# A change to a kernel

A Trainium2 kernel in raw Bass. Each change is traced through the code before it is run; then its result is given, and at the end why.

## The inputs

From the reference program:

~~~python
kernel_name = 'mk_adaln_d1_jaxref_r8_2aa181'
~~~

The reference program's inputs, by name, type and shape:

~~~text
L0_attn_x: float32 [8, 256, 512]
L0_attn_codes_attn: int32 [4, 512, 512]
L0_attn_scales_attn: float32 [4, 512, 8]
L0_attn_codes_gu: int32 [2, 1792, 512]
L0_attn_scales_gu: float32 [2, 1792, 8]
L0_attn_codes_down: int32 [512, 1792]
L0_attn_scales_down: float32 [512, 28]
L0_attn_lora_A_h: float32 [6, 16, 512]
L0_attn_lora_A_down: float32 [16, 1792]
L0_attn_lora_B_attn: float32 [4, 512, 16]
L0_attn_lora_B_gu: float32 [2, 1792, 16]
L0_attn_lora_B_down: float32 [512, 16]
L0_ffn_W_gate: float16 [1792, 512]
L0_ffn_W_up: float16 [1792, 512]
L0_ffn_W_down: float16 [512, 1792]
L0_c: float32 [8, 512]
L0_wmod: float32 [512, 3072]
~~~

## The kernel

This version passes the check below. Parts that the changes do not touch are left out, as marked.

~~~python
import concourse.bass as bass
from concourse import mybir
from contextlib import ExitStack
P = 128
NB, SEQ, H, I, R = 8, 256, 512, 1792, 16
T = NB * SEQ
KT = H // P
MT = I // P
TG, GT = 4, 512
TT = T // P
BLOCK = 64
UNIT = 12 * P
HALF = MT // 2
EPS = 1e-5
SHIFT = [-0.035814154893159866, -3.722414255142212, -0.4697154462337494, -3.2984719276428223,
         -1.0957497358322144, -2.6926143169403076, -1.9447404146194458]
OFFSET = [0.011445658281445503, 0.013174708932638168, 0.15736202895641327, 0.17014329135417938,
          0.338535875082016, 0.3751530349254608, 0.3761288821697235]
LEAD = 0.0039697647687094795
NF = len(SHIFT)
WS = 256.0
MS = 64.0
HS = 1.0 / 16.0
def adaln_kernel(nc, x, codes_attn, scales_attn, codes_gu, scales_gu, codes_down, scales_down,
                 lora_A_h, lora_A_down, lora_B_attn, lora_B_gu, lora_B_down,
                 W_gate, W_up, W_down, cond, wmod, gates_dram, out):
    f32, f16, i32 = mybir.dt.float32, mybir.dt.float16, mybir.dt.int32
# ... lines 28 to 32 left out
    with ctx:
        def sb(name, nbytes):
            return ctx.enter_context(nc.sbuf_tensor(name, [P, nbytes // 4], f32))
        def view(region, at, dt, n):
            size = 2 if dt == f16 else 4
            v = region[:, at // 4:(at + n * size) // 4]
            return v if dt == f32 else v.bitcast(dt)
        def sem(name):
            return ctx.enter_context(nc.semaphore(name))
        HID = sb("hidden_region", HALF * 2 * T * 2)
        X1 = sb("x1_region", TT * 2 * KT * P * 2)
        Z = sb("z_region", TT * H * 4)
        WD = sb("down_weights_region", MT * 2 * H * 2)
        DQ = sb("dequant_region", 5 * UNIT * 4)
        NAT = sb("natural_region", 2 * UNIT * 2)
# ... lines 48 to 63 stand in the diff
        z = view(Z, 0, f32, TT * H).rearrange("p (t n) -> p t n", t=TT)
        hid = view(HID, 0, f16, HALF * 2 * T).rearrange("p (m a n) -> p m a n", m=HALF, a=2)
        hid2 = view(HID, 0, f16, MT * 2 * GT).rearrange("p (m a n) -> p m a n", m=MT, a=2)
        WdT = view(WD, 0, f16, MT * 2 * H).rearrange("p (m a n) -> p m a n", m=MT, a=2)
# ... lines 68 to 70 left out
        acc = view(DQ, 3 * UNIT * 4, f32, 2 * UNIT).rearrange("p (s n) -> p s n", s=2)
        nat = view(NAT, 0, f16, 2 * UNIT).rearrange("p (a n) -> p a n", a=2)
        srow = view(SR, 0, f32, 2 * GT).rearrange("p (s n) -> p s n", s=2)
        A_gu = view(LSH, 0, f16, 2 * H)
        B_dn = view(LSH, 2 * H * 2, f16, H)
        codesZ = view(Z, 0, i32, 2 * UNIT).rearrange("p (s n) -> p s n", s=2)
        codesW = view(WD, 0, i32, 2 * UNIT).rearrange("p (s n) -> p s n", s=2)
        xin = view(Z, 2 * UNIT * 4, f32, 4 * 2 * H).rearrange("p (s j n) -> p s j n", s=4, j=2)
        hmod1 = view(Z, 2 * UNIT * 4 + 4 * 4096, f32, 2 * H).rearrange("p (k n) -> p k n", k=KT)
        WoT = view(HID, 32768, f16, 2 * 4 * H).rearrange("p (a o n) -> p a o n", a=2, o=4)
        M1T = view(HID, 40960, f16, 4 * 2 * H).rearrange("p (k a n) -> p k a n", k=4, a=2)
        qkvS = view(HID, 49152, f16, 2 * 2 * H).rearrange("p (s a n) -> p s a n", s=2, a=2)
        raw_sa = view(HID, 53248, f32, 128).rearrange("p (m t s) -> p m t s", m=4, t=4)
        raw_sg = view(HID, 53760, f32, 224).rearrange("p (g m s) -> p g m s", g=2, m=MT)
        raw_sd = view(HID, 54656, f32, 112).rearrange("p (t m s) -> p t m s", t=4, m=MT)
        sc_o = view(HID, 55104, f32, 32)
        sc_q = view(HID, 55232, f32, 96).rearrange("p (t m s) -> p t m s", t=4, m=3)
        rawA = view(HID, 0, f32, 6 * H + I)
        rawB = view(HID, 19456, f32, 48 * R).rearrange("p (t r) -> p t r", t=48)
        Bst = view(HID, 22528, f16, 48 * 96).rearrange("p (t c) -> p t c", t=48)
        A_at = view(WTR, 0, f16, 4 * H)
        B_at = view(WTR, 4096, f16, 4 * H)
        wm = view(X1, 0, f32, 2 * 4 * H).rearrange("p (s k n) -> p s k n", s=2, k=4)
        rows = view(X1, 16384, f32, 6 * H).rearrange("p (j n) -> p j n", j=6)
# ... lines 95 to 101 stand in the diff
        hmod2 = view(SR, 4096, f32, 2 * H).rearrange("p (k n) -> p k n", k=KT)
        ffn_nat = view(NAT, 0, f16, 2 * UNIT).rearrange("p (s n) -> p s n", s=2)
        F_gu = view(DQ, 0, f16, MT * 2 * H).rearrange("p (m g n) -> p m g n", m=MT, g=2)
        F_d = view(WD, 0, f16, MT * H).rearrange("p (m n) -> p m n", m=MT)
        orow = view(WTR, 0, f32, 2 * H).rearrange("p (s n) -> p s n", s=2)
        gateB = view(WTR, 4096, f32, 2 * H).rearrange("p (s n) -> p s n", s=2)
        bank = [ctx.enter_context(nc.psum_tensor(f"bank{i}", [P, 512], f32)) for i in range(8)]
        gate_bank, up_bank, prep_bank, out_bank = bank[0:2], bank[2:4], bank[4:6], bank[4:6]
        d_bank, ln_bank, fold_bank = bank[0:2], bank[6:8], bank[0:4]
        ffn_gu_bank = bank[2][:, :].bitcast(f16)
        ffn_d_bank = bank[3][:, 0:256].bitcast(f16)
        stack_clear, ident_ready, lora_b_in, lora_a_in, scales_in, cond_in = map(
# ... lines 114 to 129 stand in the diff
        g_done, u_done, silu_done, hid_mul, hid_hi, hid_lo = map(
            sem, ["g_done", "u_done", "silu_done", "hid_mul", "hid_hi", "hid_lo"])
        d_done, z_evac, y_step, x2_done, xg_in = map(
            sem, ["d_done", "z_evac", "y_step", "x2_done", "xg_in"])
        ffn_in = [sem("ffn_in0"), sem("ffn_in1")]
        ffn_T, ffn_gu_out, ffn_d_out = map(sem, ["ffn_T", "ffn_gu_out", "ffn_d_out"])
        gateb_in, o_done, o_mul, out_ready = map(sem, ["gateb_in", "o_done", "o_mul", "out_ready"])
        out_dma = [sem("out_dma0"), sem("out_dma1")]
        def wait(eng, s, value):
            if isinstance(value, int) and value <= 0:
# ... lines 140 to 145 stand in the diff
            def load_x(b):
                if b >= 4:
                    sp.wait_ge(ln_T, b - 3)
# ... lines 149 to 156 stand in the diff
                    src = codes_attn[3, 0:3 * P].rearrange("(t p) n -> p t n", p=P)
                elif q == 1:
                    src = codes_attn[3, 3 * P:4 * P].rearrange("(t p) n -> p t n", p=P)
                else:
                    src = codes_attn[0:3, (q - 2) * P:(q - 1) * P].rearrange("m p n -> p m n")
                n = 1 if q == 1 else 3
                sp.dma_start(codesZ[:, q % 2, 0:n * H].rearrange("p (t n) -> p t n", t=n), src)\
                    .then_inc(codes_in[q % 2], 16)
            def load_mlp(m, p, codes, first):
# ... lines 166 to 169 left out
                sp.dma_start(codes[:, p, 0:2 * H].rearrange("p (g n) -> p g n", g=2),
                             codes_gu[:, bass.ds(m * P, P)].rearrange("g p n -> p g n"))\
                    .then_inc(codes_in[p], 16)
                sp.dma_start(codes[:, p, 2 * H:3 * H].rearrange("p (t n) -> p t n", t=4),
                             codes_down[:, bass.ds(m * P, P)].rearrange("(t p) n -> p t n", p=P))\
                    .then_inc(codes_in[p], 16)
            def load_wmod(n, j):
                if n >= 2:
                    sp.wait_ge(mod_done, n - 1)
                sp.dma_start(wm[:, n % 2], wmod[:, j * H:(j + 1) * H].rearrange("(k p) n -> p k n", p=P))\
# ... lines 180 to 195 stand in the diff
                         scales_down.rearrange("(t p) s -> p t s", p=P)).then_inc(scales_mlp_in, 16)
            load_x(2)
            load_x(3)
            load_attn(4)
            sp.wait_ge(clamp_step, 8)
            sp.dma_start(gates_dram[0], rows[0:NB, 2]).then_inc(gates_out, 16)
            sp.dma_start(gates_dram[1], rows[0:NB, 5]).then_inc(gates_out, 16)
# ... lines 203 to 233 left out
            def store(tg):
                for j in range(4):
                    sp.wait_ge(out_ready, 4 * tg + j + 1)
                    sp.dma_start(out_rows[bass.ds(tg * GT + j * P, P)], orow[:, j % 2]).then_inc(out_dma[j % 2], 16)
            sp.wait_ge(x2_done, TT)
# ... lines 239 to 241 left out
                load_gate(tg + 1)
            store(3)
            sp.wait_ge(out_dma[0], 16 * TT // 2)
            sp.wait_ge(out_dma[1], 16 * TT // 2)
# ... lines 246 to 251 stand in the diff
                               pattern=[[-1, P]], channel_multiplier=1).then_inc(ident_ready, 1)
            def low_a(dst, src):
                pool.tensor_tensor(dst, src, dst, ALU.subtract).then_inc(a_ready, 1)
            def ln_power(c, n):
                pool.wait_ge(ln_var, c + 1)
                pool.tensor_tensor(rstd[:, 0:n], varpe[:, 0:n], minus_half[:, 0:n], ALU.pow).then_inc(ln_rstd, 1)
            def ln_low(L, b, dst, hmod):
                pool.wait_ge(ln_hi, L + 1)
                view4 = dst[:, bass.ds(2 * b, 2)].rearrange("p j a k n -> p a k j n")
                pool.tensor_tensor(view4[:, 1], hmod.rearrange("p k (j n) -> p k j n", j=2), view4[:, 0],
                                   ALU.subtract).then_inc(ln_lo, 1)
            def natural_low(q, p, n):
                pool.wait_ge(nat_hi, q + 1)
                t = n // 3 if n == UNIT else 0
                for c in range(3):
# ... lines 267 to 272 stand in the diff
            def mlp_tile(m, p, slot, finish):
                for tg in range(TG):
                    hidden_low(4 * m + tg, tg % 2, hid[:, slot, :, tg * GT:(tg + 1) * GT])
# ... lines 276 to 302 stand in the diff
            ln_low(6, 6, hT, hmod1)
            ln_low(7, 7, hT, hmod1)
            natural_low(Q0, 0, UNIT)
            with pool.Fori(0, 3) as i:
                mlp_tile(2 * i, 0, 2 * i, True)
                mlp_tile(2 * i + 1, 1, 2 * i + 1, True)
            mlp_tile(6, 0, 6, True)
# ... lines 310 to 320 left out
            with pool.Fori(0, TG) as tg:
                with pool.Fori(0, MT // 2) as i:
                    for s in range(2):
# ... lines 324 to 352 stand in the diff
                     else [0, 3, 4, 5, 6, 7][q])
                act.activation(nat[:, 0, 0:n], acc[:, p, 0:n], ACT.Copy).then_inc(nat_hi, 1)
            def stack(g, bk, n, dst):
                act.wait_ge(lora_T, g + 1)
                act.activation(dst, bk[0:96, 0:n * 64].bitcast(f16).rearrange("p (t n) -> p t n", t=n),
                               ACT.Copy).then_inc(lora_out, 1)
            def prep_high(j, bk, dst, src=None):
                act.wait_ge(prep_done, j + 1)
                act.activation(dst, bk[:, :] if src is None else src(bk), ACT.Copy).then_inc(prep_hi, 1)
# ... lines 362 to 373 left out
            def silu(n, s):
                act.wait_ge(g_done, n + 1)
                wait(act, hid_lo, n - 1)
                return act.activation(srow[:, s], gate_bank[s][:, :], ACT.Silu,
                                      scale=1.0 / WS)
            def hidden_high(n, s, dst):
                act.wait_ge(hid_mul, n + 1)
                act.activation(dst[:, 0], srow[:, s], ACT.Copy).then_inc(hid_hi, 1)
            act.wait_ge(codes_in[0], 16)
            for i in range(NF):
                square(0, 0, i, codesZ, UNIT)
                if i == 1:
# ... lines 386 to 423 stand in the diff
                    stack(3, bank[7], 6, loraM[0:96, 8:14, 0:128])
                if ot == 2:
                    stack(4, bank[6], 8, loraM[0:96, 0:8, 128:256])
                    stack(5, bank[7], 6, loraM[0:96, 8:14, 128:256])
                if ot == 3:
                    stack(6, bank[6], 4, B_dn[0:96].rearrange("p (t n) -> p t n", t=4))
# ... lines 430 to 437 stand in the diff
            def x1_high(tg, k):
                act.wait_ge(x1_done, 4 * tg + k + 1)
                act.activation(x1T[:, 4 * tg:4 * tg + 4, 0, k], bank[k % 2][:, :].rearrange("p (t n) -> p t n", t=4),
# ... lines 441 to 448 stand in the diff
            square(Q0, 0, 2, codesZ, UNIT)
            x1_high(0, 3)
            ln_modulate(4, 4, 0, hT, hmod1)
            x1_high(1, 0)
            square(Q0, 0, 3, codesZ, UNIT)
            x1_high(1, 1)
            ln_modulate(5, 5, 0, hT, hmod1)
            x1_high(1, 2)
# ... lines 457 to 462 stand in the diff
            ln_modulate(7, 7, 0, hT, hmod1)
            x1_high(2, 2)
            square(Q0, 0, 6, codesZ, UNIT)
# ... lines 466 to 473 stand in the diff
            prep_high(J0, prep_bank[0], WT[:, 0, 0, 0])
            square(Q1, 1, 2, codesZ, UNIT)
            x1_high(3, 3)
# ... lines 477 to 508 left out
            mlp_tile(0, 0, 0, True, True, codesZ)
            mlp_tile(1, 1, 1, True, True, codesZ)
            with act.Fori(1, 3) as i:
# ... lines 512 to 519 stand in the diff
                    act.activation(z[:, 2 * b + j], d_bank[j][:, :], ACT.Copy, scale=1.0 / (WS * HS))\
                        .then_inc(z_evac, 1)
            mlp_tile(7, 1, 0, True, True, codesW)
# ... lines 523 to 558 left out
        def _(dve):
            dve.memset(Bst[:, :, :], 0.0).then_inc(stack_clear, 1)
            K = LEAD * WS
            dve.wait_ge(scales_in, 16)
            dve.tensor_scalar(sc_o.rearrange("p (t s) -> p t s", t=4), raw_sa[:, 3], K, None, ALU.mult)
            dve.tensor_scalar(sc_q.rearrange("p t m s -> p m t s"), raw_sa[:, 0:3], K, None, ALU.mult)\
                .then_inc(scales_ready, 1)
            def linear(q, p, codes, scale, n):
                wait(dve, nat_lo, 3 * (q - 1))
                dve.scalar_tensor_tensor(acc[:, p, 0:n].rearrange("p (s c) -> p s c", c=BLOCK),
# ... lines 569 to 577 stand in the diff
                                         ALU.add, ALU.mult).then_inc(sq_used, 1)
            def prep_low(j, bk, dst, hi, src=None):
                dve.wait_ge(prep_hi, j + 1)
                dve.tensor_tensor(dst, bk[:, :] if src is None else src(bk), hi, ALU.subtract).then_inc(prep_evac, 1)
            def ln_statistics(c, tiles):
                n = len(tiles)
                for t in range(n):
                    last = dve.bn_stats(stats[:, t], tiles[t])
                last.then_inc(ln_stat, 1)
                dve.wait_ge(ln_stat, 2 * c + 1)
                for t in range(n):
                    last = dve.bn_aggr(moments[:, t], stats[:, t])
# ... lines 590 to 592 left out
            def ln_normalise(c, L, tiles, dst):
                dve.wait_ge(ln_rstd, c + 1)
                for t in range(len(tiles)):
                    last = dve.tensor_scalar(dst[t], tiles[t], moments[:, t, 0:1], rstd[:, t:t + 1],
                                             ALU.subtract, ALU.mult)
                    if t % 2:
                        last.then_inc(ln_xn, 1)
                dve.wait_ge(ln_xn, L + len(tiles) // 2)
            def x_tiles(c):
                return [xin[:, (2 * c + t // 2) % 4, t % 2] for t in range(4)]
            def ln_first(c):
                for b in (2 * c, 2 * c + 1):
                    dve.wait_ge(x_in[b % 4], 16 * (b // 4 + 1))
# ... lines 606 to 616 stand in the diff
                dve.scalar_tensor_tensor(clamp[0:NB, 1], g, -1.0, g, ALU.mult, ALU.max).then_inc(clamp_step, 1)
                dve.wait_ge(clamp_step, 4 * c + 2)
                dve.tensor_scalar(clamp[0:NB, 1], clamp[0:NB, 1], 0.25, None, ALU.max).then_inc(clamp_step, 1)
                dve.wait_ge(clamp_step, 4 * c + 3)
                dve.scalar_tensor_tensor(g, clamp[0:NB, 0], -1.0, clamp[0:NB, 1], ALU.add, ALU.mult)\
                    .then_inc(clamp_step, 1)
# ... lines 623 to 629 stand in the diff
            dve.tensor_copy(csT.rearrange("p k b -> p (k b)"), bank[7][:, 0:4 * NB]).then_inc(cs_ready, 1)
            product(0, 0, 1, UNIT)
            dve.wait_ge(lora_a_in, 16 * 7)
            dve.tensor_copy(A_at[0:96], rawA[0:96, 0:4 * H]).then_inc(a_hi, 1)
            dve.tensor_copy(A_gu[0:96], rawA[0:96, 4 * H:6 * H]).then_inc(a_hi, 1)
            dve.tensor_copy(loraM[0:96, :, 256:384], rawA[0:96, 6 * H:].rearrange("p (m n) -> p m n", m=MT))\
                .then_inc(a_hi, 1)
# ... lines 637 to 720 stand in the diff
            for k in range(KT):
# ... lines 722 to 729 stand in the diff
            prep_low(J0, prep_bank[0], WT[:, 0, 0, 1], WT[:, 0, 0, 0])
            product(Q1, 1, 1, UNIT)
            x1_low(3, 3)
# ... lines 733 to 818 left out
                    output(tg, j)
            group(0)
            with dve.Fori(1, TG) as tg:
# ... lines 822 to 828 stand in the diff
            last.then_inc(cs_T, 1)
            def lora_transpose(g, bk, t0, n):
# ... lines 831 to 840 stand in the diff
            def three_passes(dst, lhs, rhs, first, end):
                pe.matmul(dst, lhs[0], rhs[0], start=first, stop=False)
                pe.matmul(dst, lhs[0], rhs[1], start=False, stop=False)
                return pe.matmul(dst, lhs[1], rhs[0], start=False, stop=end)
            def prep(j, bk, blocks):
                wait(pe, prep_evac, j - 1)
                for c, (cols, rowf, colf) in enumerate(blocks):
                    dst = bk[:, c * P:(c + 1) * P]
                    pe.matmul(dst, nat[:, 0, cols], ident, start=True, stop=False)
                    pe.matmul(dst, nat[:, 1, cols], ident, start=False, stop=False)
                    last = pe.matmul(dst, rowf, colf, start=False, stop=True)
                last.then_inc(prep_done, 1)
            def prep_wo(q, t, ot):
                prep(ot, prep_bank[ot % 2],
                     [(slice(t * H + o * P, t * H + (o + 1) * P), A_at[0:96, 3 * H + o * P:3 * H + (o + 1) * P],
                       B_at[0:96, 3 * H + ot * P:3 * H + (ot + 1) * P]) for o in range(4)])
            def prep_qkv(ot):
                bk = prep_bank[ot % 2]
                pe.wait_ge(nat_lo, 3 * (3 + ot))
                pe.wait_ge(prep_evac, 3 + ot)
                for m in range(3):
                    pe.matmul(bk[:, :], ident, nat[:, 0, m * H:(m + 1) * H], start=(m == 0), stop=False)
                    pe.matmul(bk[:, :], ident, nat[:, 1, m * H:(m + 1) * H], start=False, stop=False)
                    last = pe.matmul(bk[:, :], B_at[0:96, m * H + ot * P:m * H + (ot + 1) * P],
                                     A_at[0:96, m * H:(m + 1) * H], start=False, stop=(m == 2))
                last.then_inc(prep_done, 1)
            def fold(ot):
# ... lines 868 to 877 stand in the diff
                for k in range(KT):
                    for j in range(2):
                        at = (k % 2) * SEQ + j * P
                        last = pe.transpose(ln_bank[k // 2][:, at:at + P], src[:, j, k * P:(k + 1) * P], identF)
                last.then_inc(ln_T, 1)
            pe.wait_ge(bst_ready, 1)
            pe.wait_ge(bst_hi, 2)
# ... lines 885 to 914 stand in the diff
                    lora_transpose(3, bank[7], 24, 6)
                elif ot == 2:
                    pe.wait_ge(lora_out, 4)
                    lora_transpose(4, bank[6], 30, 8)
                    lora_transpose(5, bank[7], 38, 6)
                else:
                    pe.wait_ge(lora_out, 6)
# ... lines 922 to 929 stand in the diff
            ln_transpose(3, xin[:, 3])
            def prep_mlp(m, p, t):
                j = J0 + 3 * m + t
                pe.wait_ge(nat_lo, 3 * (Q0 + m) + t + 1)
                lm = loraM[:, m]
                if t < 2:
                    blocks = [(slice(t * H + k * P, t * H + (k + 1) * P),
                               A_gu[0:96, t * H + k * P:t * H + (k + 1) * P], lm[0:96, t * P:(t + 1) * P])
                              for k in range(KT)]
                else:
                    blocks = [(slice(2 * H + o * P, 2 * H + (o + 1) * P), lm[0:96, 256:384],
# ... lines 941 to 1090 left out
~~~

## The check

Each version is built for the chip and then run in the instruction-level simulator with its race detector on. The run must end, and the outputs must be finite and agree with the reference within bounds. A version can fail by a data race, a semaphore race, a deadlock, NaN or inf, wrong values, a read of memory that it has not written, or a refusal by the build. The simulator fills memory that was never written with NaN and refuses most reads of bytes that still belong to an earlier tile.

## Change 1, to the kernel above

~~~diff
--- before.py
+++ after.py
@@ -48,16 +48,17 @@
         WTR = sb("weights_region", 2 * 2 * 2 * H * 2)
         SR = sb("scratch_region", 8192)
         LSH = sb("lora_shared_region", (2 * H + H) * 2)
-        CST = sb("constants_region", 512 + 256 + 256 + 512 + 1344 + 192)
+        CST = sb("constants_region", 512 + 3 * 256 + 512 + 1344 + 224)
         identF = view(CST, 0, f32, P)
         ident = view(CST, 512, f16, P)
         identS = view(CST, 768, f16, P)
-        modT = view(CST, 1024, f32, NB * 16).rearrange("p (b c) -> p b c", b=NB)
-        sc_gu = view(CST, 1536, f32, MT * 24).rearrange("p (m s) -> p m s", m=MT)
-        small = view(CST, 2880, f32, 48)
+        identK = view(CST, 1024, f16, P)
+        modT = view(CST, 1280, f32, NB * 16).rearrange("p (b c) -> p b c", b=NB)
+        sc_gu = view(CST, 1792, f32, MT * 24).rearrange("p (m s) -> p m s", m=MT)
+        small = view(CST, 3136, f32, 56)
         stats = small[:, 0:24].rearrange("p (t s) -> p t s", t=4)
         moments = small[:, 24:32].rearrange("p (t s) -> p t s", t=4)
-        varpe, rstd, minus_half = small[:, 32:36], small[:, 36:40], small[:, 40:44]
+        varpe, rstd, minus_half, offset0 = small[:, 32:36], small[:, 36:40], small[:, 40:44], small[:, 44:45]
         def acts(region):
             return view(region, 0, f16, TT * 2 * KT * P).rearrange("p (t a k n) -> p t a k n", t=TT, a=2, k=KT)
         hT, x1T, h2T = acts(HID), acts(X1), acts(X1)
@@ -95,7 +96,6 @@
         clamp = view(X1, 28672, f32, 2 * H).rearrange("p (s n) -> p s n", s=2)
         crow = view(SR, 4096, f32, H)
         csT = view(SR, 6144, f32, 4 * NB).rearrange("p (k b) -> p k b", k=4)
-        mrow = srow
         xr = view(WTR, 0, f32, 2 * H).rearrange("p (j n) -> p j n", j=2)
         gateA = view(WTR, 4096, f32, H)
         xn2 = view(SR, 0, f32, 2 * H).rearrange("p (j n) -> p j n", j=2)
@@ -114,16 +114,16 @@
             sem, ["stack_clear", "ident_ready", "lora_b_in", "lora_a_in", "scales_in", "cond_in"])
         bst_hi, bst_ready, lora_T, lora_out, a_hi, a_ready, scales_ready, scales_mlp_in = map(
             sem, ["bst_hi", "bst_ready", "lora_T", "lora_out", "a_hi", "a_ready", "scales_ready", "scales_mlp_in"])
-        silu_c, cs_T, cs_ready, mod_done, row_done, modT_T, modT_ready, clamp_step, gates_out = map(
-            sem, ["silu_c", "cs_T", "cs_ready", "mod_done", "row_done", "modT_T", "modT_ready",
+        silu_c, cs_T, cs_ready, mod_done, row_done, modT_ready, clamp_step, gates_out = map(
+            sem, ["silu_c", "cs_T", "cs_ready", "mod_done", "row_done", "modT_ready",
                   "clamp_step", "gates_out"])
         wmod_in = [sem("wmod_in0"), sem("wmod_in1")]
         codes_in = [sem("codes_in0"), sem("codes_in1")]
         x_in = [sem(f"x_in{s}") for s in range(4)]
-        sq_ready, lin_done, sq_used, chain, nat_hi, nat_lo = map(
-            sem, ["sq_ready", "lin_done", "sq_used", "chain", "nat_hi", "nat_lo"])
+        sq_ready, lead_sq, lead_sum, lead_done, lin_done, sq_used, nat_hi, nat_lo = map(
+            sem, ["sq_ready", "lead_sq", "lead_sum", "lead_done", "lin_done", "sq_used", "nat_hi", "nat_lo"])
         prep_done, prep_hi, prep_evac = map(sem, ["prep_done", "prep_hi", "prep_evac"])
-        fold_done, m_step, m_hi, m_lo = map(sem, ["fold_done", "m_step", "m_hi", "m_lo"])
+        fold_done, m_hi, m_lo = map(sem, ["fold_done", "m_hi", "m_lo"])
         ln_stat, ln_var, ln_rstd, ln_xn, ln_T, ln_mod, ln_hi, ln_lo = map(
             sem, ["ln_stat", "ln_var", "ln_rstd", "ln_xn", "ln_T", "ln_mod", "ln_hi", "ln_lo"])
         x1_done, x1_hi, x1_lo = map(sem, ["x1_done", "x1_hi", "x1_lo"])
@@ -140,6 +140,12 @@
                 return
             eng.wait_ge(s, value)
         Q0, J0 = 6, 8
+        LEADS = 7
+        def squares(q):
+            if isinstance(q, int) and q <= LEADS:
+                return NF * q - max(q - 1, 0)
+            return NF * q - LEADS
+        CODES_IN = [16, 16, 32, 32, 48, 48, 80, 80]
         block = ctx.enter_context(nc.Block())
         @block.sync
         def _(sp):
@@ -149,8 +155,11 @@
                 sp.dma_start(xin[:, b % 4], x_rows[b * SEQ:(b + 1) * SEQ].rearrange("(j p) n -> p j n", p=P))\
                     .then_inc(x_in[b % 4], 16)
             def slot_free(q):
-                wait(sp, sq_ready, 7 * (q - 1))
-                wait(sp, lin_done, q - 1)
+                if not isinstance(q, int):
+                    sp.wait_ge(sq_used, NF * (q - 1))
+                elif q >= 2:
+                    sp.wait_ge(sq_ready, squares(q - 1))
+                    sp.wait_ge(sq_used, NF * (q - 2) + 1)
             def load_attn(q):
                 slot_free(q)
                 if q == 0:
@@ -180,16 +189,27 @@
                     .then_inc(wmod_in[n % 2], 16)
             sp.dma_start(raw_sa, scales_attn.rearrange("m (t p) s -> p m t s", p=P)).then_inc(scales_in, 16)
             load_attn(0)
+            sp.dma_start(crow[0:NB], cond).then_inc(cond_in, 16)
+            sp.dma_start(rawB[:, 0:16].rearrange("p (m t) r -> p m t r", m=4),
+                         lora_B_attn.rearrange("m (t p) r -> p m t r", p=P)).then_inc(lora_b_in, 16)
+            sp.dma_start(rawB[:, 16:44].rearrange("p (g t) r -> p g t r", g=2),
+                         lora_B_gu.rearrange("g (t p) r -> p g t r", p=P)).then_inc(lora_b_in, 16)
+            sp.dma_start(rawB[:, 44:48], lora_B_down.rearrange("(t p) r -> p t r", p=P)).then_inc(lora_b_in, 16)
+            load_attn(1)
             load_wmod(0, 0)
+            for m in range(6):
+                sp.dma_start(rawA[0:96, m * H:(m + 1) * H], lora_A_h[m].unsqueeze(0).broadcast_to([6, R, H]))\
+                    .then_inc(lora_a_in, 16)
+            sp.dma_start(rawA[0:96, 6 * H:6 * H + I], lora_A_down.unsqueeze(0).broadcast_to([6, R, I]))\
+                .then_inc(lora_a_in, 16)
+            load_wmod(1, 1)
             load_x(0)
             load_x(1)
-            load_attn(1)
-            load_wmod(1, 1)
+            load_attn(2)
             load_wmod(2, 3)
-            load_attn(2)
             load_wmod(3, 4)
+            load_attn(3)
             load_wmod(4, 2)
-            load_attn(3)
             load_wmod(5, 5)
             sp.dma_start(raw_sg, scales_gu.rearrange("g (m p) s -> p g m s", p=P)).then_inc(scales_mlp_in, 16)
             sp.dma_start(raw_sd.rearrange("p t m s -> p t (m s)"),
@@ -246,6 +266,7 @@
         @block.gpsimd
         def _(pool):
             pool.memset(minus_half, -0.5)
+            pool.memset(offset0, OFFSET[0])
             pool.memset(identF, 0.0).then_inc(ident_ready, 1)
             pool.wait_ge(ident_ready, 1)
             pool.affine_select(out=identF, in_=identF, compare_op=ALU.not_equal, fill=1.0, base=0,
@@ -267,6 +288,14 @@
                     part = slice(c * t, (c + 1) * t) if t else slice(c * P, n if c == 2 else (c + 1) * P)
                     pool.tensor_tensor(nat[:, 1, part], acc[:, p, part], nat[:, 0, part], ALU.subtract)\
                         .then_inc(nat_lo, 1)
+            def lead(q, p, scale, n):
+                pool.wait_ge(lead_sq, q)
+                pool.tensor_tensor(acc[:, p, 0:n], acc[:, p, 0:n], offset0.broadcast_to([P, n]), ALU.add)\
+                    .then_inc(lead_sum, 1)
+                pool.wait_ge(lead_sum, q)
+                blocks = acc[:, p, 0:n].rearrange("p (s c) -> p s c", c=BLOCK)
+                pool.tensor_tensor(blocks, blocks, scale.unsqueeze(2).broadcast_to([P, n // BLOCK, BLOCK]),
+                                   ALU.mult).then_inc(lead_done, 1)
             def hidden_low(n, s, dst):
                 pool.wait_ge(hid_hi, n + 1)
                 pool.tensor_tensor(dst[:, 1], srow[:, s], dst[:, 0], ALU.subtract).then_inc(hid_lo, 1)
@@ -276,27 +305,34 @@
                     if finish and tg == 0:
                         natural_low(Q0 + m + 1, 1 - p, UNIT)
             grp = slice(32, 48)
-            ln_power(0, 4)
-            pool.wait_ge(ln_rstd, 1)
+            pool.wait_ge(scales_ready, 1)
+            lead(1, 1, sc_o[:, 24:32], H)
             pool.wait_ge(a_hi, 3)
+            pool.wait_ge(lead_done, 1)
             low_a(A_at[grp], rawA[grp, 0:4 * H])
-            pool.wait_ge(a_ready, 1)
-            natural_low(0, 0, UNIT)
-            pool.wait_ge(nat_lo, 3)
             low_a(A_gu[grp], rawA[grp, 4 * H:6 * H])
             low_a(loraM[grp, :, 256:384], rawA[grp, 6 * H:].rearrange("p (m n) -> p m n", m=MT))
             pool.wait_ge(a_ready, 3)
+            ln_power(0, 4)
+            natural_low(0, 0, UNIT)
+            lead(2, 0, sc_q[:, 0].rearrange("p m s -> p (m s)"), UNIT)
             natural_low(1, 1, H)
+            lead(3, 1, sc_q[:, 1].rearrange("p m s -> p (m s)"), UNIT)
             ln_low(0, 0, hT, hmod1)
             natural_low(2, 0, UNIT)
+            lead(4, 0, sc_q[:, 2].rearrange("p m s -> p (m s)"), UNIT)
             ln_low(1, 1, hT, hmod1)
-            for ot in range(1, 4):
-                natural_low(2 + ot, ot % 2, UNIT)
-                if ot == 3:
-                    ln_power(1, 4)
+            natural_low(3, 1, UNIT)
+            lead(5, 1, sc_q[:, 3].rearrange("p m s -> p (m s)"), UNIT)
+            natural_low(4, 0, UNIT)
+            pool.wait_ge(scales_ready, 2)
+            lead(6, 0, sc_gu[:, 0], UNIT)
+            natural_low(5, 1, UNIT)
+            ln_power(1, 4)
             ln_low(2, 2, hT, hmod1)
             ln_low(3, 3, hT, hmod1)
             ln_power(2, 4)
+            lead(7, 1, sc_gu[:, 1], UNIT)
             ln_low(4, 4, hT, hmod1)
             ln_power(3, 4)
             ln_low(5, 5, hT, hmod1)
@@ -324,29 +360,26 @@
                         hidden_low(4 * MT + tg * MT + 2 * i + s, s, hid2[:, 2 * i + s])
         @block.scalar
         def _(act):
-            act.dma_start(crow[0:NB], cond).then_inc(cond_in, 16)
-            act.dma_start(rawB[:, 0:16].rearrange("p (m t) r -> p m t r", m=4),
-                          lora_B_attn.rearrange("m (t p) r -> p m t r", p=P)).then_inc(lora_b_in, 16)
-            for m in range(6):
-                act.dma_start(rawA[0:96, m * H:(m + 1) * H], lora_A_h[m].unsqueeze(0).broadcast_to([6, R, H]))\
-                    .then_inc(lora_a_in, 16)
-            act.dma_start(rawB[:, 16:44].rearrange("p (g t) r -> p g t r", g=2),
-                          lora_B_gu.rearrange("g (t p) r -> p g t r", p=P)).then_inc(lora_b_in, 16)
-            act.dma_start(rawB[:, 44:48], lora_B_down.rearrange("(t p) r -> p t r", p=P)).then_inc(lora_b_in, 16)
-            act.dma_start(rawA[0:96, 6 * H:6 * H + I], lora_A_down.unsqueeze(0).broadcast_to([6, R, I]))\
-                .then_inc(lora_a_in, 16)
             act.wait_ge(ident_ready, 2)
             act.activation(ident, identF, ACT.Copy).then_inc(ident_ready, 1)
             act.activation(identS, identF, ACT.Copy, scale=WS * HS).then_inc(ident_ready, 1)
+            act.activation(identK, identF, ACT.Copy, scale=3.0 * WS / HS).then_inc(ident_ready, 1)
             act.wait_ge(cond_in, 16)
             act.activation(crow[0:NB], crow[0:NB], ACT.Silu).then_inc(silu_c, 1)
             def square(q, p, i, codes, n):
-                if i == 0:
+                if isinstance(q, int) and 0 < q <= LEADS and i <= 3:
+                    act.wait_ge(sq_used, NF * q + i - 3)
+                elif i == 0:
                     wait(act, sq_used, NF * q)
                 elif i >= 3:
                     act.wait_ge(sq_used, NF * q + i - 2)
                 act.activation(sq[:, i % 3, 0:n], codes[:, p, 0:n], ACT.Square, bias=SHIFT[i], scale=0.25)\
                     .then_inc(sq_ready, 1)
+            def lead_square(q, p, n):
+                act.wait_ge(codes_in[p], CODES_IN[q])
+                wait(act, nat_lo, 3 * (q - 1))
+                act.activation(acc[:, p, 0:n], codesZ[:, p, 0:n], ACT.Square, bias=SHIFT[0], scale=0.25)\
+                    .then_inc(lead_sq, 1)
             def natural_high(q, p, n):
                 act.wait_ge(sq_used, NF * (q + 1))
                 wait(act, prep_done, (J0 + 3 * (q - Q0)) if not isinstance(q, int) or q >= Q0
@@ -386,38 +419,39 @@
                     act.wait_ge(lora_b_in, 48)
                     act.wait_ge(stack_clear, 1)
                     act.activation(Bst[:, :, 0:R], rawB[:, :, :], ACT.Copy, scale=WS).then_inc(bst_hi, 1)
+                if i == 4:
+                    lead_square(1, 1, H)
                 if i == 2:
                     act.activation(Bst[:, :, 32:32 + R], rawB[:, :, :], ACT.Copy, scale=WS).then_inc(bst_hi, 1)
             stack(0, bank[0], 8, B_at[0:96, 0:1024].rearrange("p (t n) -> p t n", t=8))
             stack(1, bank[1], 8, B_at[0:96, 1024:2048].rearrange("p (t n) -> p t n", t=8))
-            act.wait_ge(codes_in[1], 16)
-            square(1, 1, 0, codesZ, H)
-            natural_high(0, 0, UNIT)
             for i in range(1, NF):
                 square(1, 1, i, codesZ, H)
-            act.wait_ge(codes_in[0], 16 * 2)
-            square(2, 0, 0, codesZ, UNIT)
-            for t in range(3):
-                prep_high(t, prep_bank[t % 2], WoT[:, 0, :, t * P:(t + 1) * P],
-                          lambda bk: bk[:, :].rearrange("p (o n) -> p o n", o=4))
-            natural_high(1, 1, H)
+                if i == 2:
+                    natural_high(0, 0, UNIT)
+            lead_square(2, 0, UNIT)
             for ot in range(4):
                 p = ot % 2
-                if ot > 0:
-                    act.wait_ge(codes_in[p], 16 * (ot // 2 + 2))
-                for i in range(1 if ot == 0 else 0, NF):
+                for i in range(1, NF):
                     square(2 + ot, p, i, codesZ, UNIT)
-                    if ot > 0 and i == 0:
+                    if ot == 0 and i < 4:
+                        prep_high(i - 1, prep_bank[(i - 1) % 2], WoT[:, 0, :, (i - 1) * P:i * P],
+                                  lambda bk: bk[:, :].rearrange("p (o n) -> p o n", o=4))
+                    if ot == 0 and i == 3:
+                        natural_high(1, 1, H)
+                    if ot > 0 and i == 1:
                         natural_high(1 + ot, 1 - p, UNIT)
-                    if ot == 1 and i == 1:
+                    if ot == 1 and i == 2:
                         ln_modulate(1, 1, 0, hT, hmod1)
-                    if i == 3 and ot == 0:
+                    if i == 4:
+                        lead_square(3 + ot, 1 - p, UNIT)
+                    if i == 5 and ot == 0:
                         prep_high(3, prep_bank[1], WoT[:, 0, :, 3 * P:4 * P],
                                   lambda bk: bk[:, :].rearrange("p (o n) -> p o n", o=4))
-                    elif i == 3:
+                    elif i == 4 and ot > 0:
                         prep_high(3 + ot, prep_bank[1 - p], qkvS[:, 1 - p, 0])
                 if ot == 0:
-                    act.wait_ge(modT_ready, 1)
+                    act.wait_ge(modT_ready, 4)
                     ln_modulate(0, 0, 0, hT, hmod1)
                 if ot == 1:
                     stack(2, bank[6], 8, loraM[0:96, 0:8, 0:128])
@@ -430,8 +464,9 @@
             natural_high(5, 1, UNIT)
             prep_high(7, prep_bank[1], qkvS[:, 1, 0])
             for ht in range(KT):
-                act.wait_ge(m_step, ht + 1)
-                act.activation(M1T[:, ht, 0], mrow[:, ht % 2], ACT.Copy).then_inc(m_hi, 1)
+                act.wait_ge(fold_done, ht + 1)
+                act.activation(M1T[:, ht, 0], fold_bank[ht][:, :], ACT.Copy, scale=MS / (3.0 * WS * WS))\
+                    .then_inc(m_hi, 1)
             ln_modulate(2, 2, 0, hT, hmod1)
             ln_modulate(3, 3, 0, hT, hmod1)
             act.wait_ge(gates_out, 32)
@@ -441,8 +476,6 @@
                                ACT.Copy, scale=1.0 / MS).then_inc(x1_hi, 1)
             Q1 = Q0 + 1
             x1_high(0, 0)
-            act.wait_ge(codes_in[0], 48 + 32)
-            square(Q0, 0, 0, codesZ, UNIT)
             x1_high(0, 1)
             square(Q0, 0, 1, codesZ, UNIT)
             x1_high(0, 2)
@@ -457,6 +490,7 @@
             square(Q0, 0, 4, codesZ, UNIT)
             x1_high(1, 3)
             ln_modulate(6, 6, 0, hT, hmod1)
+            lead_square(Q1, 1, UNIT)
             x1_high(2, 0)
             square(Q0, 0, 5, codesZ, UNIT)
             x1_high(2, 1)
@@ -466,8 +500,6 @@
             x1_high(2, 3)
             natural_high(Q0, 0, UNIT)
             x1_high(3, 0)
-            act.wait_ge(codes_in[1], 48 + 32)
-            square(Q1, 1, 0, codesZ, UNIT)
             x1_high(3, 1)
             square(Q1, 1, 1, codesZ, UNIT)
             x1_high(3, 2)
@@ -512,8 +544,8 @@
                 mlp_tile(2 * i, 0, 2 * i, True, True, codesZ)
                 mlp_tile(2 * i + 1, 1, 2 * i + 1, True, True, codesZ)
             mlp_tile(6, 0, 6, True, True, codesZ)
-            act.wait_ge(sq_ready, NF * (Q0 + 9))
-            act.wait_ge(lin_done, Q0 + 9)
+            act.wait_ge(sq_ready, squares(Q0 + 9))
+            act.wait_ge(lin_done, Q0 + 9 - LEADS)
             with act.Fori(0, NB) as b:
                 for j in range(2):
                     act.wait_ge(d_done, 2 * b + j + 1)
@@ -569,9 +601,15 @@
                                          codes[:, p, 0:n].rearrange("p (s c) -> p s c", c=BLOCK), -7.0,
                                          scale.unsqueeze(2).broadcast_to([P, n // BLOCK, BLOCK]),
                                          ALU.add, ALU.mult).then_inc(lin_done, 1)
-                dve.wait_ge(lin_done, q + 1)
+                dve.wait_ge(lin_done, q + 1 if isinstance(q, int) and q == 0 else q + 1 - LEADS)
             def product(q, p, i, n):
-                dve.wait_ge(sq_ready, NF * q + i + 1)
+                if i == 0 and isinstance(q, int) and 0 < q <= LEADS:
+                    dve.wait_ge(lead_done, q)
+                    dve.scalar_tensor_tensor(acc[:, p, 0:n], codesZ[:, p, 0:n], -7.0, acc[:, p, 0:n],
+                                             ALU.add, ALU.mult).then_inc(sq_used, 1)
+                    return
+                lead = 1 if isinstance(q, int) and 0 < q <= LEADS else 0
+                dve.wait_ge(sq_ready, squares(q) + i + 1 - lead)
                 if i > 0:
                     dve.wait_ge(sq_used, NF * q + i)
                 dve.scalar_tensor_tensor(acc[:, p, 0:n], sq[:, i % 3, 0:n], OFFSET[i], acc[:, p, 0:n],
@@ -606,11 +644,7 @@
                 ln_statistics(c, x_tiles(c))
             def mod_row(n, j):
                 dve.wait_ge(mod_done, n + 1)
-                src = ln_bank[n % 2][0:NB, :]
-                if j in (1, 4):
-                    dve.tensor_scalar(rows[0:NB, j], src, 1.0, None, ALU.add).then_inc(row_done, 1)
-                else:
-                    dve.tensor_copy(rows[0:NB, j], src).then_inc(row_done, 1)
+                dve.tensor_copy(rows[0:NB, j], ln_bank[n % 2][0:NB, :]).then_inc(row_done, 1)
             def clamp_gate(c, j):
                 g = rows[0:NB, j]
                 dve.tensor_scalar(clamp[0:NB, 0], g, 0.0, 2.0, ALU.is_ge, ALU.mult).then_inc(clamp_step, 1)
@@ -623,7 +657,7 @@
                 dve.wait_ge(clamp_step, 4 * c + 4)
             wo_view = lambda bk: bk[:, :].rearrange("p (o n) -> p o n", o=4)
             dve.wait_ge(scales_ready, 1)
-            dve.wait_ge(codes_in[0], 16)
+            dve.wait_ge(codes_in[0], CODES_IN[0])
             linear(0, 0, codesZ, sc_o[:, 0:24], UNIT)
             product(0, 0, 0, UNIT)
             dve.wait_ge(cs_T, 1)
@@ -637,84 +671,64 @@
             dve.wait_ge(bst_hi, 1)
             dve.scalar_tensor_tensor(Bst[:, :, 64:64 + R], rawB[:, :, :], WS, Bst[:, :, 0:R], ALU.mult, ALU.subtract)\
                 .then_inc(bst_ready, 1)
-            product(0, 0, 2, UNIT)
-            ln_first(0)
-            product(0, 0, 3, UNIT)
-            ln_normalise(0, 0, x_tiles(0), x_tiles(0))
-            mod_row(0, 0)
-            product(0, 0, 4, UNIT)
-            product(0, 0, 5, UNIT)
-            mod_row(1, 1)
-            product(0, 0, 6, UNIT)
-            dve.wait_ge(codes_in[1], 16)
-            linear(1, 1, codesZ, sc_o[:, 24:32], H)
+            for i in range(2, NF):
+                product(0, 0, i, UNIT)
             for i in range(NF):
                 product(1, 1, i, H)
-            mod_row(2, 3)
-            dve.wait_ge(codes_in[0], 16 * 2)
-            linear(2, 0, codesZ, sc_q[:, 0].rearrange("p m s -> p (m s)"), UNIT)
-            for t in range(3):
-                prep_low(t, prep_bank[t % 2], WoT[:, 1, :, t * P:(t + 1) * P], WoT[:, 0, :, t * P:(t + 1) * P], wo_view)
+            ln_first(0)
             for ot in range(4):
                 p = ot % 2
-                if ot > 0:
-                    dve.wait_ge(codes_in[p], 16 * (ot // 2 + 2))
-                    linear(2 + ot, p, codesZ, sc_q[:, ot].rearrange("p m s -> p (m s)"), UNIT)
                 for i in range(NF):
                     product(2 + ot, p, i, UNIT)
-                    if i == 1 and ot == 0:
-                        mod_row(3, 4)
+                    if ot == 0 and i in (0, 1, 2):
+                        prep_low(i, prep_bank[i % 2], WoT[:, 1, :, i * P:(i + 1) * P],
+                                 WoT[:, 0, :, i * P:(i + 1) * P], wo_view)
+                    if ot == 0 and i == 1:
+                        dve.wait_ge(mod_done, 4)
+                        src = bank[3][:, 0:NB * 16].rearrange("p (g h c b) -> p h g c b", g=2, h=2, b=NB)
+                        dst = modT.rearrange("p b (g h c) -> p h g c b", g=2, h=2)
+                        for g in range(2):
+                            dve.tensor_copy(dst[:, 0, g], src[:, 0, g]).then_inc(modT_ready, 1)
+                            dve.tensor_scalar(dst[:, 1, g], src[:, 1, g], 1.0, None, ALU.add).then_inc(modT_ready, 1)
+                    if ot == 0 and i == 2:
+                        ln_normalise(0, 0, x_tiles(0), x_tiles(0))
+                    if i == 3 and ot == 0:
+                        prep_low(3, prep_bank[1], WoT[:, 1, :, 3 * P:4 * P], WoT[:, 0, :, 3 * P:4 * P], wo_view)
+                    elif i == 3:
+                        prep_low(3 + ot, prep_bank[1 - p], qkvS[:, 1 - p, 1], qkvS[:, 1 - p, 0])
                     if i == 4 and ot == 0:
                         mod_row(4, 2)
                     if i == 5 and ot == 0:
                         mod_row(5, 5)
-                    if i == 5 and ot == 0:
-                        dve.wait_ge(modT_T, 1)
-                        dve.tensor_copy(modT, bank[3][:, 0:NB * 16].rearrange("p (c b) -> p b c", b=NB))\
-                            .then_inc(modT_ready, 1)
-                    if i == 3 and ot == 0:
-                        prep_low(3, prep_bank[1], WoT[:, 1, :, 3 * P:4 * P], WoT[:, 0, :, 3 * P:4 * P], wo_view)
-                    elif i == 3:
-                        prep_low(3 + ot, prep_bank[1 - p], qkvS[:, 1 - p, 1], qkvS[:, 1 - p, 0])
                 if ot == 1:
-                    dve.wait_ge(row_done, 6)
+                    dve.wait_ge(row_done, 2)
                     clamp_gate(0, 2)
                     clamp_gate(1, 5)
+                    dve.wait_ge(scales_mlp_in, 32)
+                    dve.tensor_scalar(sc_gu[:, :, 0:16].rearrange("p m (g s) -> p g m s", g=2), raw_sg, K, None,
+                                      ALU.mult)
+                    dve.tensor_scalar(sc_gu[:, :, 16:24].rearrange("p m (t s) -> p t m s", t=4), raw_sd, K, None,
+                                      ALU.mult).then_inc(scales_ready, 1)
             ln_first(1)
-            dve.wait_ge(scales_mlp_in, 32)
-            dve.tensor_scalar(sc_gu[:, :, 0:16].rearrange("p m (g s) -> p g m s", g=2), raw_sg, K, None, ALU.mult)
-            dve.tensor_scalar(sc_gu[:, :, 16:24].rearrange("p m (t s) -> p t m s", t=4), raw_sd, K, None,
-                              ALU.mult).then_inc(scales_ready, 1)
+            prep_low(7, prep_bank[1], qkvS[:, 1, 1], qkvS[:, 1, 0])
             ln_normalise(1, 2, x_tiles(1), x_tiles(1))
-            prep_low(7, prep_bank[1], qkvS[:, 1, 1], qkvS[:, 1, 0])
             for ht in range(KT):
-                dve.wait_ge(fold_done, 1)
-                if ht >= 2:
-                    dve.wait_ge(m_lo, ht - 1)
-                dve.tensor_scalar(mrow[:, ht % 2], fold_bank[ht][:, :], MS / (3.0 * WS * WS), None, ALU.mult)\
-                    .then_inc(chain, 1)
-                dve.wait_ge(chain, ht + 1)
-                blk = mrow[:, ht % 2, ht * P:(ht + 1) * P]
-                dve.scalar_tensor_tensor(blk, identF, MS, blk, ALU.mult, ALU.add).then_inc(m_step, 1)
                 dve.wait_ge(m_hi, ht + 1)
-                dve.tensor_tensor(M1T[:, ht, 1], mrow[:, ht % 2], M1T[:, ht, 0], ALU.subtract).then_inc(m_lo, 1)
+                dve.scalar_tensor_tensor(M1T[:, ht, 1], fold_bank[ht][:, :], MS / (3.0 * WS * WS), M1T[:, ht, 0],
+                                         ALU.mult, ALU.subtract).then_inc(m_lo, 1)
             def x1_low(tg, k):
                 dve.wait_ge(x1_hi, 4 * tg + k + 1)
                 dve.scalar_tensor_tensor(x1T[:, 4 * tg:4 * tg + 4, 1, k],
                                          bank[k % 2][:, :].rearrange("p (t n) -> p t n", t=4), 1.0 / MS,
                                          x1T[:, 4 * tg:4 * tg + 4, 0, k], ALU.mult, ALU.subtract).then_inc(x1_lo, 1)
             Q1 = Q0 + 1
-            dve.wait_ge(scales_ready, 2)
             for tg in range(2):
                 x1_low(tg, 0)
                 ln_first(2 + tg)
                 x1_low(tg, 1)
                 ln_normalise(2 + tg, 4 + 2 * tg, x_tiles(2 + tg), x_tiles(2 + tg))
                 x1_low(tg, 2)
-                if tg == 0:
-                    dve.wait_ge(codes_in[0], 48 + 32)
-                    linear(Q0, 0, codesZ, sc_gu[:, 0], UNIT)
-                else:
+                if tg == 1:
                     product(Q0, 0, 1, UNIT)
                 x1_low(tg, 3)
                 product(Q0, 0, 2 * tg, UNIT)
@@ -722,8 +736,6 @@
                 x1_low(2, k)
                 product(Q0, 0, 3 + k, UNIT)
             x1_low(3, 0)
-            dve.wait_ge(codes_in[1], 48 + 32)
-            linear(Q1, 1, codesZ, sc_gu[:, 1], UNIT)
             x1_low(3, 1)
             product(Q1, 1, 0, UNIT)
             x1_low(3, 2)
@@ -822,7 +834,7 @@
                 group(tg)
         @block.tensor
         def _(pe):
-            pe.wait_ge(ident_ready, 4)
+            pe.wait_ge(ident_ready, 5)
             pe.wait_ge(silu_c, 1)
             for k in range(KT):
                 last = pe.transpose(bank[7][:, k * NB:(k + 1) * NB], crow[0:NB, k * P:(k + 1) * P], identF[0:NB, 0:NB])
@@ -831,10 +843,16 @@
                 for t in range(n):
                     last = pe.transpose(bk[0:96, t * 64:(t + 1) * 64].bitcast(f16), Bst[:, t0 + t], ident)
                 last.then_inc(lora_T, 1)
+            def mod_columns(n):
+                pe.wait_ge(wmod_in[n % 2], 16 * (n // 2 + 1))
+                for c in range(KT):
+                    for k in range(KT):
+                        at = (4 * n + c) * NB
+                        last = pe.matmul(bank[3][:, at:at + NB], wm[:, n % 2, k, c * P:(c + 1) * P], csT[:, k],
+                                         start=(k == 0), stop=(k == 3))
+                last.then_inc(mod_done, 1)
             def mod_rows(n):
                 pe.wait_ge(wmod_in[n % 2], 16 * (n // 2 + 1))
-                if n >= 2:
-                    pe.wait_ge(row_done, n - 1)
                 for k in range(KT):
                     last = pe.matmul(ln_bank[n % 2][0:NB, :], csT[:, k], wm[:, n % 2, k], start=(k == 0), stop=(k == 3))
                 last.then_inc(mod_done, 1)
@@ -868,10 +886,12 @@
                 pe.wait_ge(prep_evac, 5 + ot)
                 for ht in range(KT):
                     cols = slice(ht * P, (ht + 1) * P)
+                    if ot == 3:
+                        pe.matmul(fold_bank[ht][:, cols], identS, identK, start=False, stop=False)
                     last = three_passes(fold_bank[ht][:, :], [qkvS[:, ot % 2, 0, cols], qkvS[:, ot % 2, 1, cols]],
                                         [WoT[:, 0, ot], WoT[:, 1, ot]], ot == 0, ot == 3)
-                if ot == 3:
-                    last.then_inc(fold_done, 1)
+                    if ot == 3:
+                        last.then_inc(fold_done, 1)
             def ln_transpose(L, src):
                 pe.wait_ge(ln_xn, L + 1)
                 wait(pe, ln_mod, L)
@@ -885,30 +905,24 @@
             lora_transpose(0, bank[0], 0, 8)
             lora_transpose(1, bank[1], 8, 8)
             pe.wait_ge(cs_ready, 1)
-            mod_rows(0)
-            mod_rows(1)
+            mod_columns(0)
+            mod_columns(1)
+            mod_columns(2)
+            mod_columns(3)
+            mod_rows(4)
+            mod_rows(5)
             pe.wait_ge(lora_out, 2)
             pe.wait_ge(a_ready, 1)
             pe.wait_ge(nat_lo, 3)
-            for t in range(2):
+            for t in range(3):
                 prep_wo(0, t, t)
-            mod_rows(2)
-            prep_wo(0, 2, 2)
             pe.wait_ge(nat_lo, 6)
             prep_wo(1, 0, 3)
-            mod_rows(3)
-            pe.wait_ge(row_done, 4)
-            for c, j in enumerate([0, 1, 3, 4]):
-                for k in range(KT):
-                    at = (4 * c + k) * NB
-                    last = pe.transpose(bank[3][:, at:at + NB], rows[0:NB, j, k * P:(k + 1) * P], identF[0:NB, 0:NB])
-            last.then_inc(modT_T, 1)
-            mod_rows(4)
-            mod_rows(5)
             for ot in range(4):
                 if ot == 0:
-                    pe.wait_ge(row_done, 6)
+                    pe.wait_ge(row_done, 2)
                     ln_transpose(0, xin[:, 0])
+                    ln_transpose(1, xin[:, 1])
                 elif ot == 1:
                     pe.wait_ge(ln_mod, 2)
                     lora_transpose(2, bank[6], 16, 8)
@@ -922,8 +936,7 @@
                     lora_transpose(6, bank[6], 44, 4)
                 prep_qkv(ot)
                 if ot == 0:
-                    ln_transpose(1, xin[:, 1])
-                    pe.wait_ge(modT_ready, 1)
+                    pe.wait_ge(modT_ready, 4)
                 fold(ot)
             pe.wait_ge(lora_out, 7)
             ln_transpose(2, xin[:, 2])
~~~

### Trace

1. Hunks in order.
   - Constants: CST grows to 3360 bytes with `identK` and `offset0`.
   - `mrow` is dropped.
   - Semaphores: `modT_T`, `chain` and `m_step` go; `lead_sq`, `lead_sum` and `lead_done` come.
   - `LEADS = 7`, `squares(q)` and `CODES_IN` are new.
   - SP: new `slot_free`; the scalar queue's loads move here, reordered.
   - Pool: `offset0` memset, `lead`, a new order of `low_a`, `natural_low`, `ln_power`, and `lead(1..7)`.
   - Scalar: `identK`, `square` thresholds, `lead_square`, prep order, M1T high read directly from `fold_bank`.
   - Vector: `product` i = 0 for q 1..7, `squares` counts, modT from bank 3, M1T low.
   - Tensor: `mod_columns` into bank 3, identity folded into banks 0–3, `fold_done` counted per ht.

2. Space. The regions are 57344 + 32768 + 32768 + 28672 + 30720 + 6144 + 8192 + 8192 + 3072 + 3360 = 211232 bytes. The Trainium skill gives about 208 KiB usable, so about 1,600 bytes remain. `small` starts at 3136 and ends at 3360; `offset0` is column 44. It fits.

3. `identK` and the fold. identS holds 16 and identK holds 3·256·16 = 12288, exact in fp16. Their product 196608 equals 3·WS·WS, so after `MS / (3.0 * WS * WS)` the diagonal gains MS, as the removed vector step added. The matmul has `start=False` and comes at ot = 3, after ot = 0 opened the bank and set its bits, so it adds. Scalar waits `fold_done` ht + 1, vector waits `m_hi` ht + 1: the two never read one bank together.

4. `mod_columns`. Is reopening bank 3 with `start=(k == 0)` for each column block harmful? Each 8-column group ends before the next begins, and clearing drops bits, not data. Index 4n + c with n = 2g + h matches the `(g h c b)` view; h = 1 gets the +1. Vector waits `mod_done` 4, and `fold(0)` waits `modT_ready` 4. `mod_rows(4)` and `mod_rows(5)` use banks 6 and 7, and `row_done` 2 counts exactly those two rows.

5. Counts. `squares`: unit 0 emits 7 and units 1..7 emit 6 each, so squares(1) = 7, squares(2) = 13, squares(8) = 49 either way. `square` at q = 2, i = 1 overwrites slot 1, last read by product (1,4), `sq_used` 12; the wait is 14 + 1 − 3 = 12. i = 3 needs product (1,6), 14; it waits 14. i = 4 needs product (2,1), 16; it waits 16. For q = 8 `lin_done` is awaited at 2, the second `linear`. At the end squares(15) = 98 and 15 − 7 = 8 agree with seven further linears plus one.

6. Does `product` i = 0 read codes with no `codes_in` wait? `dve.wait_ge(lead_done, q)` follows pool's `lead_sq` wait, which follows the scalar wait on `CODES_IN[q]`. For q = 6 that is 48 + 32 = 80. `sc_gu` is guarded by pool's `scales_ready` 2.

7. Startup order. SP's `load_attn(2)` needs `sq_ready` 7 and `sq_used` 1. Scalar's unit 0 needs `lora_b_in`, loaded earlier on SP, and `lead_square(1, 1, H)` needs `codes_in[1]` 16, also loaded earlier. Vector needs `lora_a_in` 112, likewise earlier. Pool's `ln_power(0, 4)` needs `ln_first(0)`, which vector reaches after unit 1; scalar's unit 1 squares precede `lead_square(2, 0, UNIT)`, which alone needs `nat_lo` 3. No cycle there.

8. Attention loop, ot = 0. Vector's `prep_low(i)` for i = 0, 1, 2 needs `prep_hi` i + 1; scalar issues it after square i + 1, whose waits are 12, 13, 14. `prep_low(3)` after product 3 needs `prep_high(3)` after square 5, which waits 17 = products 0..2 of unit 2. `lead_square(3, 1)` needs `nat_lo` 6, from natural_low(1), which pool runs before `lead(3, 1, …)`. The middle trips go the same way, and `lead_square(6, 0)` at ot = 3 needs `nat_lo` 15, from natural_low(4), before pool's `lead(6)`. This part moves.

9. Now the last lead. Pool's printed order is `ln_power(2, 4)`, `lead(7, 1, sc_gu[:, 1], UNIT)`, `ln_low(4, 4, …)`, `ln_power(3, 4)`. Can pool pass `lead(7)` when it must? `pool.wait_ge(lead_sq, q)` asks for 7. The seventh increment is scalar's `lead_square(Q1, 1, UNIT)`, placed after `square(Q0, 0, 4, codesZ, UNIT)`, `x1_high(1, 3)` and `ln_modulate(6, 6, …)`.

10. `square(Q0, 0, 4)`: q = 6, i = 4 exceeds 3, so the `elif i >= 3` branch waits `sq_used` 42 + 2 = 44. Units 0..5 give 42; product (6,0) gives 43; product (6,1) gives 44. On vector, `product(Q0, 0, 2 * tg, UNIT)` at tg = 0 is product (6,0). Product (6,1) is under `if tg == 1`, after `x1_low(1, 0)`, `ln_first(3)`, `x1_low(1, 1)`, `ln_normalise(3, 6, …)` and `x1_low(1, 2)`.

11. `ln_normalise(3, …)` begins with `dve.wait_ge(ln_rstd, c + 1)`, which is 4. Only `ln_power` increments `ln_rstd`, once a call: calls 0, 1, 2 give 3, and the fourth is `ln_power(3, 4)`, after `lead(7)` on pool. Could pool run it ahead? The wait sits in pool's own instruction stream, and the Trainium skill describes the queues of vector, scalar and pool as strict FIFO, so nothing passes it.

12. The cycle is closed: pool's `lead(7)` waits for scalar's `lead_square(7)`; scalar is held at `square(6, 4)` for `sq_used` 44; vector is held in `ln_normalise(3)` at `ln_rstd` 3 for `ln_power(3, 4)` behind `lead(7)`. In the earlier version pool had no `lead(7)` before `ln_power(3, 4)`, so vector could go on. A second edge agrees: `ln_modulate(6)` must follow transposes of normalised tiles from the same `ln_normalise(3)`.

13. Remaining: the three `low_a` calls run without waits between, yet they write disjoint tensors, and PE's wait on `a_ready` 1 is met by the first in pool order. The bodies of `mlp_tile` and `load_mlp` are partly left out; they come later than the stall or do not feed it.

14. Forecast: no race or bad read was found before this point. The wait cycle among pool, scalar and vector does not depend on timing, so the run should stop at unit 7's lead, with `lead_sq` 6, `sq_used` 43 and `ln_rstd` 3.

Verdict before the run: it deadlocks (chance of passing: 3 in 100).

### Result

The version deadlocked.

~~~text
DeadlockException: Deadlock detected!
simulate(): machine quiescent with 27 timeline(s) still parked — deadlock:
  core 0 I-1047: parked on SemWait { wait: SyncWait { sync_type: semaphore, id: 151, ant_name: Some("ln_lo"), wait_mode: sem_ge_imm, wait_value: Some(5), wait_reg: None }, receive_overhead_ns: 8 }
  core 0 I-2305: parked on SemWait { wait: SyncWait { sync_type: semaphore, id: 146, ant_name: Some("ln_rstd"), wait_mode: sem_ge_imm, wait_value: Some(4), wait_reg: None }, receive_overhead_ns: 7 }
[cut]
~~~

## Trying a fix

Step 12 found this cycle. I-2305, `ln_rstd` 4, is vector's `ln_normalise(3)`; I-1047, `ln_lo` 5, is likely scalar's `ln_modulate(5)` waiting for `ln_low(4)`. Both producers follow `lead(7)` on pool, so it must move behind `ln_low(6)`, matching scalar's order.

~~~diff
--- before.py
+++ after.py
@@ -333,9 +333,9 @@
             ln_low(3, 3, hT, hmod1)
             ln_power(2, 4)
-            lead(7, 1, sc_gu[:, 1], UNIT)
             ln_low(4, 4, hT, hmod1)
             ln_power(3, 4)
             ln_low(5, 5, hT, hmod1)
             ln_low(6, 6, hT, hmod1)
+            lead(7, 1, sc_gu[:, 1], UNIT)
             ln_low(7, 7, hT, hmod1)
             natural_low(Q0, 0, UNIT)
~~~

Pool now supplies `ln_lo` 5 and 6 and `ln_rstd` 4 before it waits for `lead_sq` 7, so scalar can pass `ln_modulate(6)` and reach `lead_square(7)`. Vector first needs `lead_done` 7 at product (7,0), after `x1_low(3, 1)`. No count or space changes. The remaining risk is a fault in the MLP phase, whose bodies are partly left out and which the stall hid. Chance of passing: 88 in 100.

The patched version passed the check.

The run confirms that the cycle is gone and that no later fault was hidden; nothing was run on a chip. The patch cures the fault and gives up no part of the change, only lead 7's earlier place on pool. "so it must move behind `ln_low(6)`" says too much: directly behind `ln_low(5)` likely serves too, untried. The reading of I-1047, and of what `ln_modulate(6)` needs, guesses at a left-out body.

## Why change 1 failed

The rule comes from the code: a wait in an in-order stream withholds every increment printed behind it, so the awaited producer must not depend on one of them. The Trainium skill calls the pool queue strict FIFO.

Before the change pool had no lead, and nothing stood between `ln_power(2, 4)` and `ln_low(4, 4, hT, hmod1)` that waited for a later step of scalar. The waits are the program's own, so a chip would hang too (not run).

The trace in hindsight. Steps 9 to 11 decided it. Step 10 counts that square's wait correctly, but step 12 is likely false on one point: "scalar is held at `square(6, 4)` for `sq_used` 44". `ln_modulate(5, 5, 0, hT, hmod1)` stands before that square and likely waits for `ln_low(4)`, which would free the single `hmod1`, so scalar most likely stops there. The trace did not follow `ln_low(4)` behind `lead(7)` as a blocked producer. The cycle through `ln_rstd` that it named is real by itself. Space, `squares` and `sq_used` 43 recount correctly, and the patched version's pass agrees with step 14 that no race or bad read came before the stall.

To carry over. When work moves onto an in-order engine with a new wait, list every semaphore increment that the later instructions of that engine make, and check that the awaited producer depends on none of these increments, neither through the waits ahead of it on its own engine nor through a chain over other engines.
